# AdaLN block: decay-scan and convolution mixer, top-1 expert feed-forward, gated residuals

A Trainium2 kernel in raw Bass, and a series of changes to it. Each change is traced through the code, then its result is given.

The kernel handles 32 rows of 512 tokens by 256 channels, with 8 experts of width 512, so `DC` = 2, `TT` = 4, `FC` = 4 and `E` = 8. Each compute engine runs a hand-ordered `prologue` followed by `slot(i)` calls that overlap several rows, and every cross-engine dependency is a semaphore count. The prologue also computes the modulation columns, splits the expert weights into high and low parts with `w1_hi` and `w1_lo`, and transposes and combines `W2` with `Wo`. Many buffers serve twice: `rT`, `hid`, `w1_raw` and slots of `xr` hold raw weights before they hold row data. Each PSUM tensor is one full bank, shared in turn by the tensor, scalar and vector engines.

## The inputs

The reference program's inputs, by name, type and shape:

~~~text
L0_attn_x: float32 [32, 512, 256]
L0_attn_decay_logit: float32 [256]
L0_attn_W: float32 [256, 256]
L0_attn_b: float32 [256]
L0_attn_conv_w: float32 [256, 1, 5]
L0_attn_conv_b: float32 [256]
L0_ffn_Wp1: float32 [256, 128]
L0_ffn_bp1: float32 [128]
L0_ffn_Wp2: float32 [128, 8]
L0_ffn_bp2: float32 [8]
L0_ffn_W1: float32 [8, 256, 512]
L0_ffn_b1: float32 [8, 512]
L0_ffn_W2: float32 [8, 512, 256]
L0_ffn_b2: float32 [8, 256]
L0_ffn_Wo: float32 [256, 256]
L0_ffn_bo: float32 [256]
L0_c: float32 [32, 256]
L0_wmod: float32 [256, 1536]
~~~

## The kernel

This version passes the check below. Parts that the changes do not touch are left out, as marked.

~~~python
import concourse.bass as bass
from concourse import mybir
from contextlib import ExitStack
def adaln_attention_ffn_kernel(nc, x, decay_logit, W, b, conv_w, conv_b, Wp1, bp1, Wp2, bp2,
                               W1, b1, W2, b2, Wo, bo, c_in, wmod, out):
    f32 = mybir.dt.float32
    f32r = mybir.dt.float32r
    u32 = mybir.dt.uint32
    ALU = mybir.AluOpType
    ACT = mybir.ActivationFunctionType
    P = 128
    B, T, D = x.shape
    E, _, F = W1.shape
    NAV = Wp1.shape[1]
    TAPS = conv_w.shape[2]
    PAD = (TAPS - 1) // 2
    TT = T // P
    DC = D // P
    FC = F // P
    TPB = 512 // D
    HB = TT // TPB
    NX = 6
    NMOD = 6 * D // 512
    EPS = 1e-5
    ROOT_D = 16.0
    assert ROOT_D * ROOT_D == D
    OUT_SCALE = 0.3
    GATE_MIN = 0.25
    SA, CA, GA, SB, CB, GB = (DC * n for n in range(6))
    GAB = 6 * DC
    MODS = 7 * DC
    UP = DC * F
    DOWN = FC * D
    U_B1 = 2 * UP
    U_BETA = U_B1 + FC
    UPW = U_BETA + DC
# ... lines 37 to 39 left out
    VECS = V_BP1 + 1
    up_table = nc.dram_tensor("up_table", (E, P, UPW), f32, kind="Internal").ap()
    def tok(dram):
        return dram.rearrange("(t p) d -> p t d", p=P)
    with ExitStack() as ctx:
        def sb(name, shape, dt=f32):
            return ctx.enter_context(nc.sbuf_tensor(name, shape, dt))
        def bank(name):
            return ctx.enter_context(nc.psum_tensor(name, [P, 512], f32))
        def sem(name):
            return ctx.enter_context(nc.semaphore(name))
# ... lines 51 to 79 left out
        nmr2 = sb("nmr2", [P, TT])
        xn = sb("xn", [P, TT, D])
        h = sb("h", [P, DC, T + 2 * PAD])
        S = sb("S", [P, DC, T])
        S_hi = sb("S_hi", [P, DC, T], f32r)
        S_lo = sb("S_lo", [P, DC, T], f32r)
        rT = sb("rT", [P, DC, T])
        hid = sb("hid", [P, DC, T])
        hid_hi = sb("hid_hi", [P, 2, DC, T], f32r)
        hid_lo = sb("hid_lo", [P, 2, DC, T], f32r)
        nav = sb("nav", [P, 1])
        top8 = sb("top8", [1, 8])
        sel8 = sb("sel8", [1, 2, 8], u32)
        up_w = sb("up_w", [P, 2, UPW], f32r)
        down_w = sb("down_w", [P, 2, 2, DOWN], f32r)
        gbeta = sb("gbeta", [P, DC])
        g = sb("g", [P, 2, T])
        g_hi = sb("g_hi", [P, FC, T], f32r)
        g_lo = sb("g_lo", [P, FC, T], f32r)
        xn1 = S[:, :, :].rearrange("p c t -> p (c t)").rearrange("p (j d) -> p j d", d=D)
        hid_at = [hid[:, :, :], w1_raw[:, 0]]
        hid_gated = w1_raw[:, 1]
        w_nat = xn[:, 0:DC]
        def flat(n):
            return xr[:, n].rearrange("p t d -> p (t d)")
        wmod_sb = [[g[:, 0], g[:, 1], flat(2)[:, 0:512]], [flat(2)[:, 512:1024], flat(5)[:, 0:512], flat(5)[:, 512:1024]]]
        W2_AT = (3, 4, 5, 3, 4, 5, 4, 5)
        def w2_nat(e):
            return flat(W2_AT[e]).rearrange("p (f d) -> p f d", d=D)
        def nth(at, e):
            return at[:e + 1].count(at[e])
        def w2T(e):
            return w1_raw[:, 0] if e % 2 else g[:, :, :]
        W1_AT = (0, 1, 2, 3, 1, 2, 1, 2)
        def w1_nat(e):
            return (rT[:, :, :], hid[:, :, :], w1_raw[:, 1], flat(2).rearrange("p (c f) -> p c f", f=F))[W1_AT[e]]
        split_room = [t.rearrange("p a b c -> p (a b c)") for t in (hid_hi, hid_lo)]
        split_room += [g_lo.rearrange("p a b -> p (a b)")]
        split_room += [down_w[:, 0].rearrange("p k n -> p (k n)"), down_w[:, 1].rearrange("p k n -> p (k n)"),
                       up_w[:, 0, 0:2 * UP], up_w[:, 1, 0:2 * UP], split_room[2]]
        Y = [bank("Y0"), bank("Y1")]
        TR = [bank("TR0"), bank("TR1")]
        U = [bank("U0"), bank("U1")]
        Q = [bank("Q0"), bank("Q1")]
        s_vecs = sem("s_vecs")
        s_c = sem("s_c")
        s_w = sem("s_w")
        s_wo = sem("s_wo")
        s_wmod = [sem(f"s_wmod{n}") for n in range(NMOD)]
        s_small = sem("s_small")
        s_w1 = [sem(f"s_w1_{n}") for n in range(4)]
        s_w2 = {n: sem(f"s_w2_{n}") for n in (3, 4, 5)}
        s_split_out = [sem(f"s_split_out{k}") for k in range(4)]
        s_params = sem("s_params")
        s_const = sem("s_const")
        s_cT = sem("s_cT")
        s_vecT = sem("s_vecT")
        s_sigmoid = sem("s_sigmoid")
        s_keep = sem("s_keep")
        s_silu = sem("s_silu")
        s_vec_cols = sem("s_vec_cols")
        s_bias = sem("s_bias")
        s_fresh = sem("s_fresh")
        s_mod_mm = sem("s_mod_mm")
        s_mods1 = sem("s_mods1")
        s_mods_read = sem("s_mods_read")
        s_gate = sem("s_gate")
        s_mods = sem("s_mods")
        s_wT = sem("s_wT")
        s_mix_hi = sem("s_mix_hi")
        s_mix_lo = sem("s_mix_lo")
        s_betaT = sem("s_betaT")
# ... lines 152 to 202 left out
        VECS_LOADED = 16 * 7
        SMALL_LOADED = 16 * 4
        CONV_HEAD = 4
        WARM_UP = 14
        CONV_ORDER = sorted(((k, c) for k in range(TAPS) for c in range(DC)), key=lambda kc: DC * kc[0] + (DC + 1) * kc[1])
        def wait(eng, s, v):
            if v > 0:
                eng.wait_ge(s, v)
        def row(r):
            return 0 <= r < B
        def col(n, r):
            return mods[:, n, r:r + 1]
        def g_taken(eng, i, f):
            if f < FC - 1:
                wait(eng, down_step, (FC - 1) * (i - 1) + f + 1 if i else 0)
            else:
                wait(eng, down_done, DC * i)
        block = ctx.enter_context(nc.Block())
        @block.sync
        def _(sp):
            def load_x(r):
                sp.dma_start(xr[:, r % NX], tok(x[r])).then_inc(x_loaded[r % NX], 16)
            def load_w2(e):
                sp.dma_start(w2_nat(e), W2[e].rearrange("(c p) d -> p c d", p=P)).then_inc(s_w2[W2_AT[e]], 16)
            def load_w1(e):
                wait(sp, s_w1_lo, max((k + 1 for k in range(e) if W1_AT[k] == W1_AT[e]), default=0))
                sp.dma_start(w1_nat(e), W1[e].rearrange("(c p) f -> p c f", p=P)).then_inc(s_w1[W1_AT[e]], 16)
            def split_out(e):
                sp.wait_ge(s_w1_lo, e + 1)
                sp.dma_start(up_table[e, :, 0:2 * UP], split_room[e].bitcast(f32)).then_inc(s_split_out[e // 2], 16)
            def rows(v, n):
                return vec_rows[v:v + n, :]
            load_x(0)
            for dst, src in [(rows(V_DECAY, DC), decay_logit.rearrange("(r p) -> r p", p=P)),
                             (rows(V_B, DC), b.rearrange("(r p) -> r p", p=P)),
                             (rows(V_CONV, DC), conv_b.rearrange("(r p) -> r p", p=P)),
                             (rows(V_BO, DC), bo.rearrange("(r p) -> r p", p=P)),
                             (rows(V_B1, E * FC), b1.rearrange("e (r p) -> (e r) p", p=P)),
                             (rows(V_B2, E * DC), b2.rearrange("e (r p) -> (e r) p", p=P)),
                             (rows(V_BP1, 1), bp1.rearrange("(r p) -> r p", p=P))]:
                sp.dma_start(dst, src).then_inc(s_vecs, 16)
            for n in range(NMOD - 1):
                sp.wait_ge(s_wmod[n], 16 * DC)
            load_w1(0)
            sp.dma_start(w_nat, W.rearrange("(c p) d -> p c d", p=P)).then_inc(s_w, 16)
            load_w2(0)
            sp.dma_start(wo[:, :, :], Wo.rearrange("(c p) d -> p c d", p=P)).then_inc(s_wo, 16)
            load_w1(1)
            sp.dma_start(taps[:, :, :], conv_w.rearrange("(c p) o k -> p c (o k)", p=P)).then_inc(s_small, 16)
            load_w2(1)
            load_x(1)
            load_w1(2)
            sp.wait_ge(s_mod_mm, 1)
            load_w2(2)
            load_w1(3)
            split_out(0)
            sp.wait_ge(s_vec_cols, 1)
            sp.dma_start(up_table.rearrange("e p n -> p e n")[:, :, U_B1:U_BETA],
                         vecs[:, V_B1:V_B1 + E * FC].rearrange("p (e f) -> p e f", f=FC)).then_inc(s_params, 16)
            load_w1(4)
            split_out(1)
            load_w1(5)
            split_out(2)
            sp.wait_ge(s_w1_lo, 4)
            load_x(2)
            sp.dma_start(wp1[:, :, :], Wp1.rearrange("(c p) n -> p c n", p=P)).then_inc(s_small, 16)
            sp.dma_start(wp2[:, :], Wp2).then_inc(s_small, 16)
            sp.dma_start(bp2_sb[:, :], bp2.rearrange("(o e) -> o e", o=1)).then_inc(s_small, 16)
            load_w1(6)
            split_out(3)
            sp.wait_ge(s_beta3, DC)
            sp.dma_start(up_table.rearrange("e p n -> p e n")[:, :, U_BETA:UPW], beta3[:, :, :]).then_inc(s_params, 16)
            load_w1(7)
            split_out(4)
# ... lines 277 to 280 left out
            def fetch(r):
# ... lines 282 to 287 left out
                wait(sp, gelu_out, FC * (r - 1))
                wait(sp, gbeta_ready, r - 1)
                wait(sp, down_done, DC * (r - 1))
                sp.wait_ge(sel_ready, r + 1)
                e = sp.value_load(sel8[0:1, par, 0:1], min_val=0, max_val=E - 1)
                sp.dma_start(up_w[:, par].bitcast(f32), up_table[bass.ds(e, 1)].rearrange("o p n -> p (o n)")).then_inc(up_loaded[par], 16)
                if r == 0:
                    sp.wait_ge(s_down_lo, 2 * E)
# ... lines 296 to 315 left out
        def _(pool):
            nc.gpsimd.memset(ident[:, :], 0.0).then_inc(s_const, 1)
            nc.gpsimd.memset(minus_half[:, :], -0.5).then_inc(s_const, 1)
            nc.gpsimd.memset(h[:, :, :], 0.0).then_inc(s_const, 1)
            pool.wait_ge(s_const, 3)
            nc.gpsimd.affine_select(out=ident[:, :], in_=ident[:, :], compare_op=ALU.not_equal, fill=1.0,
                                    base=0, pattern=[[-1, P]], channel_multiplier=1).then_inc(s_const, 1)
            def norm(r, stats_ready, used, st, rstd, nmr, step, ready):
                pool.wait_ge(stats_ready, HB * (r + 1))
                wait(pool, used, TT * r)
                nc.gpsimd.tensor_scalar(rstd[:, :], st[:, :, 2], D * EPS, None, ALU.add).then_inc(step, 1)
                nc.gpsimd.tensor_scalar(nmr[:, :], st[:, :, 1], -1.0, None, ALU.mult)
                pool.wait_ge(step, 2 * r + 1)
                nc.gpsimd.tensor_tensor(rstd[:, :], rstd[:, :], minus_half[:, :], ALU.pow).then_inc(step, 1)
                pool.wait_ge(step, 2 * r + 2)
                nc.gpsimd.tensor_tensor(nmr[:, :], nmr[:, :], rstd[:, :], ALU.mult).then_inc(ready, 1)
            def w1_lo(e):
                pool.wait_ge(s_w1_hi, e + 1)
                room = split_room[e]
                nc.gpsimd.tensor_tensor(room[:, UP:2 * UP], w1_nat(e).rearrange("p c f -> p (c f)"),
                                        room[:, 0:UP].bitcast(f32), ALU.subtract).then_inc(s_w1_lo, 1)
            def g_low(i, f):
                n = FC * i + f
                g_taken(pool, i, f)
                pool.wait_ge(g_hi_ready, n + 1)
                nc.gpsimd.tensor_tensor(g_lo[:, f], g[:, f % 2], g_hi[:, f].bitcast(f32), ALU.subtract).then_inc(g_lo_ready, 1)
            def norm1(r):
                norm(r, stats1_ready, xn1_ready, st1, rstd1, nmr1, rstd1_step, norm1_ready)
            def s_low0(r):
                wait(pool, mix_done, DC * r)
                pool.wait_ge(S_hi_ready, DC * r + 1)
                nc.gpsimd.tensor_tensor(S_lo[:, 0], S[:, 0], S_hi[:, 0].bitcast(f32), ALU.subtract).then_inc(S_lo_ready[0], 1)
            def gates():
                pool.wait_ge(s_mods_read, 1)
                nc.gpsimd.tensor_scalar(gate_sign[:, :, :, :], gate_raw[:, :, :, :], 0.0, 2.0, ALU.is_ge, ALU.mult).then_inc(s_gate, 1)
                pool.wait_ge(s_gate, 1)
                nc.gpsimd.tensor_scalar(gate_sign[:, :, :, :], gate_sign[:, :, :, :], -1.0, None, ALU.add).then_inc(s_gate, 1)
                pool.wait_ge(s_gate, 2)
                nc.gpsimd.tensor_tensor(gate_size[:, :, :, :], gate_raw[:, :, :, :], gate_sign[:, :, :, :], ALU.mult).then_inc(s_gate, 1)
                pool.wait_ge(s_gate, 3)
                nc.gpsimd.tensor_scalar(gate_size[:, :, :, :], gate_size[:, :, :, :], GATE_MIN, None, ALU.max).then_inc(s_gate, 1)
                pool.wait_ge(s_gate, 4)
                for q, m in enumerate((GA, GB)):
                    ins = nc.gpsimd.tensor_tensor(mods[:, m:m + DC], gate_size[:, q], gate_sign[:, q], ALU.mult)
                ins.then_inc(s_gate, 1)
                pool.wait_ge(s_gate, 5)
                pool.wait_ge(s_bias, 1)
                for c in range(DC):
                    ins = nc.gpsimd.tensor_scalar(mods[:, GAB + c], mods[:, GA + c], bias_bc[:, c:c + 1], None, ALU.mult)
                ins.then_inc(s_mods, 1)
            def norm2(r):
                norm(r, stats2_ready, xn2_ready, st2, rstd2, nmr2, rstd2_step, norm2_ready)
            def hid_low(r):
                wait(pool, up_done, FC * (r - 1))
                if r == 0:
                    pool.wait_ge(s_split_out[0], 32)
                for c in range(DC):
                    pool.wait_ge(hid_hi_ready, DC * r + c + 1)
                    nc.gpsimd.tensor_tensor(hid_lo[:, r % 2, c], hid_at[r % 2][:, c], hid_hi[:, r % 2, c].bitcast(f32),
                                            ALU.subtract).then_inc(hid_lo_ready, 1)
            def prologue():
                norm1(0)
                w1_lo(0)
                gates()
                s_low0(0)
                w1_lo(1)
                norm1(1)
                w1_lo(2)
                w1_lo(3)
                s_low0(1)
                w1_lo(4)
                norm2(0)
                w1_lo(5)
                norm1(2)
                w1_lo(6)
                hid_low(0)
                w1_lo(7)
                s_low0(2)
                norm1(3)
            def slot(i):
                if row(i + 1):
                    norm2(i + 1)
                if row(i):
                    g_low(i, 0)
                    g_low(i, 1)
                    wait(pool, hid_gated_ready, DC * i)
                    pool.wait_ge(up_loaded[i % 2], 16 * (i // 2 + 1))
                    nc.gpsimd.tensor_tensor(gbeta[:, :], up_w[:, i % 2, U_BETA:UPW].bitcast(f32), mods[:, GB:GB + DC, i],
                                            ALU.mult).then_inc(gbeta_ready, 1)
                if row(i + 1):
                    hid_low(i + 1)
                if row(i + 4):
                    norm1(i + 4)
                if row(i):
                    g_low(i, 2)
                    g_low(i, 3)
                if row(i + 3):
                    s_low0(i + 3)
# ... lines 414 to 417 left out
        def _(act):
            def load_w2(e):
                act.dma_start(w2_nat(e), W2[e].rearrange("(c p) d -> p c d", p=P)).then_inc(s_w2[W2_AT[e]], 16)
            act.dma_start(c_nat[:, :], c_in).then_inc(s_c, 16)
            for n in range(NMOD):
                for c in range(DC):
                    act.dma_start(wmod_sb[c][n], wmod[c * P:(c + 1) * P, n * 512:(n + 1) * 512]).then_inc(s_wmod[n], 16)
            act.wait_ge(s_cT, 1)
            for c in range(DC):
# ... lines 427 to 431 left out
            def normalise(r, to, rstd, nmr, norm_ready, ready):
                act.wait_ge(norm_ready, r + 1)
                for j in range(TT):
                    nc.scalar.activation(to[:, j], xr[:, r % NX, j], ACT.Identity, bias=nmr[:, j:j + 1],
                                         scale=rstd[:, j:j + 1]).then_inc(ready, 1)
            def w1_hi(e):
                act.wait_ge(s_w1[W1_AT[e]], 16 * nth(W1_AT, e))
                if e == 7:
                    act.wait_ge(s_split_out[1], 32)
                nc.scalar.copy(split_room[e][:, 0:UP], w1_nat(e).rearrange("p c f -> p (c f)")).then_inc(s_w1_hi, 1)
            def w2T_copy(e):
                act.wait_ge(s_w2T_mm, e + 1)
                wait(act, s_comb, 2 * (e - 1))
                for c in range(DC):
                    nc.scalar.copy(w2T(e)[:, c], U[c][:, :]).then_inc(s_w2T, 1)
                nxt = [n for n in range(max(e + 1, 3), E) if W2_AT[n] == W2_AT[e]]
                if nxt and e != 3:
                    load_w2(nxt[0])
            def down_high(e, k):
                act.wait_ge(s_comb, 2 * e + k + 1)
                nc.scalar.activation(down_tab[:, e, 0, k * 512:(k + 1) * 512], Q[k][:, :], ACT.Copy,
                                     scale=OUT_SCALE).then_inc(s_down_hi, 1)
            def mix_high():
                act.wait_ge(s_wT, 1)
                act.wait_ge(s_fresh, 1)
                for c in range(DC):
                    nc.scalar.activation(mix_w[:, 0, c], Y[0][:, c * D:(c + 1) * D], ACT.Copy,
                                         scale=fresh[:, c:c + 1]).then_inc(s_mix_hi, 1)
            def s_high(r, c):
                wait(act, mix_done, DC * r)
                act.wait_ge(S_ready, DC * r + c + 1)
                nc.scalar.copy(S_hi[:, c], S[:, c]).then_inc(S_hi_ready, 1)
            def gelu(i, f):
                n = FC * i + f
                act.wait_ge(up_done, n + 1)
                wait(act, g_lo_ready, n - 1)
                nc.scalar.activation(g[:, f % 2], U[f % 2][:, :], ACT.Gelu,
                                     bias=up_w[:, i % 2, U_B1 + f:U_B1 + f + 1].bitcast(f32)).then_inc(gelu_out, 1)
            def g_high(i, f):
                n = FC * i + f
                act.wait_ge(gelu_out, n + 1)
                g_taken(act, i, f)
                nc.scalar.copy(g_hi[:, f], g[:, f % 2]).then_inc(g_hi_ready, 1)
            def gate1(r):
                wait(act, t4_done, HB * (r - 2))
                if r == 0:
                    act.wait_ge(s_mods, 1)
                    act.wait_ge(s_w1_lo, 1)
                for c in range(DC):
                    act.wait_ge(conv_done, DC * r + c + 1)
                    nc.scalar.activation(rT[:, c], Y[c][:, :], ACT.Identity, bias=col(GAB + c, r),
                                         scale=col(GA + c, r)).then_inc(r1_ready, 1)
            def xn1_of(r):
                for q in S_lo_ready:
                    wait(act, q, r)
                normalise(r, xn1, rstd1, nmr1, norm1_ready, xn1_ready)
            def xn2_of(r):
                if r == 0:
                    act.wait_ge(s_wT, 1)
                wait(act, t3_done, DC * r)
                normalise(r, xn, rstd2, nmr2, norm2_ready, xn2_ready)
            def hid_of(r):
                wait(act, hid_lo_ready, DC * r)
                if r == 0:
                    act.wait_ge(s_w1_lo, 7)
                if r == 1:
                    act.wait_ge(s_comb, 2 * E)
                for c in range(DC):
                    act.wait_ge(t3_done, DC * r + c + 1)
                    nc.scalar.activation(hid_at[r % 2][:, c], TR[c][:, :], ACT.Identity, bias=col(SB + c, r),
                                         scale=col(CB + c, r)).then_inc(hid_ready, 1)
            def hid_high(r):
                wait(act, up_done, FC * (r - 1))
                if r == 0:
                    act.wait_ge(s_split_out[0], 32)
                for c in range(DC):
                    act.wait_ge(hid_ready, DC * r + c + 1)
                    nc.scalar.copy(hid_hi[:, r % 2, c], hid_at[r % 2][:, c]).then_inc(hid_hi_ready, 1)
            def nav_of(r):
                act.wait_ge(r_nav, r + 1)
                nc.scalar.activation(nav[:, :], U[1][:, 0:1], ACT.Gelu, bias=vecs[:, V_BP1:V_BP1 + 1]).then_inc(nav_ready, 1)
            def h_of(r):
                if r == 0:
                    act.wait_ge(s_const, 4)
                    act.wait_ge(s_mods1, 1)
                for c in range(DC):
                    act.wait_ge(t1_done, DC * r + c + 1)
                    wait(act, conv_done, DC * (r - 1) + c + 1)
                    nc.scalar.activation(h[:, c, PAD:PAD + T], TR[c][:, :], ACT.Identity, bias=col(SA + c, r),
                                         scale=col(CA + c, r)).then_inc(h_ready, 1)
            def prologue():
                xn1_of(0)
                w1_hi(0)
                h_of(0)
                w2T_copy(0)
                s_high(0, 0)
                mix_high()
                s_high(0, 1)
                w1_hi(1)
                down_high(0, 0)
                w2T_copy(1)
                down_high(0, 1)
                w1_hi(2)
                xn1_of(1)
                down_high(1, 0)
                w2T_copy(2)
                down_high(1, 1)
                w1_hi(3)
                down_high(2, 0)
                h_of(1)
                w2T_copy(3)
                down_high(2, 1)
                gate1(0)
                w1_hi(4)
                s_high(1, 0)
                s_high(1, 1)
                down_high(3, 0)
                w2T_copy(4)
                down_high(3, 1)
                w1_hi(5)
                down_high(4, 0)
                xn2_of(0)
                w2T_copy(5)
                down_high(4, 1)
                xn1_of(2)
                w1_hi(6)
                down_high(5, 0)
                hid_of(0)
                w2T_copy(6)
                down_high(5, 1)
                h_of(2)
                gate1(1)
                w1_hi(7)
                down_high(6, 0)
                w2T_copy(7)
                down_high(6, 1)
                hid_high(0)
                s_high(2, 0)
                nav_of(0)
                s_high(2, 1)
                down_high(7, 0)
                down_high(7, 1)
            def slot(i):
                if row(i + 3):
                    xn1_of(i + 3)
                if row(i + 1):
                    xn2_of(i + 1)
                if row(i):
                    gelu(i, 0)
                    g_high(i, 0)
                    gelu(i, 1)
                    g_high(i, 1)
                if row(i + 1):
                    hid_of(i + 1)
                    hid_high(i + 1)
                    nav_of(i + 1)
                if row(i + 2):
                    gate1(i + 2)
                if row(i):
                    gelu(i, 2)
                if row(i + 3):
                    h_of(i + 3)
                if row(i):
                    g_high(i, 2)
                if row(i + 3):
                    s_high(i + 3, 0)
                if row(i):
                    gelu(i, 3)
                    g_high(i, 3)
                if row(i + 3):
                    s_high(i + 3, 1)
                if row(i):
                    act.wait_ge(gbeta_ready, i + 1)
                    wait(act, oT_ready, DC * i)
                    if i == 0:
                        act.wait_ge(s_w1_lo, E)
                    for c in range(DC):
                        nc.scalar.activation(hid_gated[:, c], hid_at[i % 2][:, c], ACT.Identity, bias=gbeta[:, c:c + 1],
                                             scale=col(GB + c, i)).then_inc(hid_gated_ready, 1)
            prologue()
            for i in range(B + 1):
                slot(i)
        @block.vector
        def _(dve):
            dve.wait_ge(s_sigmoid, DC)
            for c in range(DC):
                nc.vector.tensor_tensor(silu_cT[:, c], sigmoid_cT[:, c], U[0][:, c * B:(c + 1) * B], ALU.mult).then_inc(s_silu, 1)
            def pair_stats(st, r, k):
                pair = xr[:, r % NX, k * TPB:(k + 1) * TPB].rearrange("p t d -> p d t")
                return nc.vector.bn_stats(st[:, k * TPB:(k + 1) * TPB].rearrange("p t s -> p (t s)"), pair)
            def stats1(r):
                dve.wait_ge(x_loaded[r % NX], 16 * (r // NX + 1))
                wait(dve, norm1_ready, r)
                for k in range(HB):
                    pair_stats(st1, r, k).then_inc(stats1_ready, 1)
            def vec_columns():
                dve.wait_ge(s_vecT, 1)
                nc.vector.tensor_copy(vecs[:, :], U[1][:, 0:VECS]).then_inc(s_vec_cols, 1)
                dve.wait_ge(s_vec_cols, 1)
                nc.vector.tensor_tensor(bias_bc[:, :], vecs[:, V_B:V_B + DC], vecs[:, V_CONV:V_CONV + DC], ALU.add).then_inc(s_bias, 1)
                dve.wait_ge(s_keep, 1)
                nc.vector.tensor_scalar(fresh[:, :], keep[:, :], -1.0, 1.0, ALU.mult, ALU.add).then_inc(s_fresh, 1)
            def mods_setup():
                dve.wait_ge(s_mod_mm, 1)
                view = Y[1][:, 0:6 * DC * B].rearrange("p (m r) -> p m r", r=B)
                nc.vector.tensor_copy(mods[:, SA:SA + DC], view[:, SA:SA + DC])
                nc.vector.tensor_scalar(mods[:, CA:CA + DC], view[:, CA:CA + DC], ROOT_D, ROOT_D, ALU.mult, ALU.add).then_inc(s_mods1, 1)
                for q, m in enumerate((GA, GB)):
                    nc.vector.tensor_copy(gate_raw[:, q], view[:, m:m + DC])
                nc.vector.tensor_copy(mods[:, SB:SB + DC], view[:, SB:SB + DC])
                nc.vector.tensor_scalar(mods[:, CB:CB + DC], view[:, CB:CB + DC], ROOT_D, ROOT_D, ALU.mult, ALU.add).then_inc(s_mods_read, 1)
            def mix_low():
                dve.wait_ge(s_mix_hi, DC)
                for c in range(DC):
                    nc.vector.scalar_tensor_tensor(out=mix_w[:, 1, c], in0=Y[0][:, c * D:(c + 1) * D], scalar=fresh[:, c:c + 1],
                                                   in1=mix_w[:, 0, c].bitcast(f32), op0=ALU.mult, op1=ALU.subtract).then_inc(s_mix_lo, 1)
            def betas():
                dve.wait_ge(s_betaT, 1)
                for c in range(DC):
                    nc.vector.tensor_scalar(beta3[:, :, c], TR[0][:, c * E:(c + 1) * E], vecs[:, V_BO + c:V_BO + c + 1], OUT_SCALE,
                                            ALU.add, ALU.mult).then_inc(s_beta3, 1)
            def down_low(e, k):
                dve.wait_ge(s_down_hi, 2 * e + k + 1)
                nc.vector.scalar_tensor_tensor(out=down_tab[:, e, 1, k * 512:(k + 1) * 512], in0=Q[k][:, :], scalar=OUT_SCALE,
                                               in1=down_tab[:, e, 0, k * 512:(k + 1) * 512].bitcast(f32),
                                               op0=ALU.mult, op1=ALU.subtract).then_inc(s_down_lo, 1)
            def conv(r, first, last):
                for k, c in CONV_ORDER[first:last]:
                    if k == 0:
                        dve.wait_ge(mix_done, DC * r + c + 1)
                    else:
                        dve.wait_ge(conv_step[c], (TAPS - 1) * r + k)
                    ins = nc.vector.scalar_tensor_tensor(out=Y[c][:, :], in0=h[:, c, k:k + T], scalar=taps[:, c, k:k + 1],
                                                         in1=Y[c][:, :], op0=ALU.mult, op1=ALU.add)
                    ins.then_inc(conv_step[c] if k < TAPS - 1 else conv_done, 1)
            def s_low1(r):
                wait(dve, mix_done, DC * r)
                dve.wait_ge(S_hi_ready, DC * r + 2)
                nc.vector.tensor_tensor(S_lo[:, 1], S[:, 1], S_hi[:, 1].bitcast(f32), ALU.subtract).then_inc(S_lo_ready[1], 1)
            def residual1(r, k):
                ts = slice(k * TPB, (k + 1) * TPB)
                dve.wait_ge(t2_done, HB * r + k + 1)
                nc.vector.tensor_tensor(xr[:, r % NX, ts], xr[:, r % NX, ts], TR[k][:, :].rearrange("p (t d) -> p t d", d=D),
                                        ALU.add).then_inc(x1_ready, 1)
                if k == 0:
                    wait(dve, norm2_ready, r)
                dve.wait_ge(x1_ready, HB * r + k + 1)
                pair_stats(st2, r, k).then_inc(stats2_ready, 1)
            def router(r):
                dve.wait_ge(r_logits, r + 1)
                nc.vector.max(top8[:, :], U[1][0:1, 8:8 + E]).then_inc(top_ready, 1)
                dve.wait_ge(top_ready, r + 1)
                nc.vector.max_index(sel8[:, r % 2], top8[:, :], U[1][0:1, 8:8 + E]).then_inc(sel_ready, 1)
            def scan(r, c):
                dve.wait_ge(t1_done, DC * (r + 1))
                dve.wait_ge(h_ready, DC * r + c + 1)
                nc.vector.tensor_tensor_scan(S[:, c], keep[:, c:c + 1].to_broadcast([P, T]), h[:, c, PAD:PAD + T],
                                             0.0, ALU.mult, ALU.add).then_inc(S_ready, 1)
            def prologue():
                stats1(0)
                vec_columns()
                mods_setup()
                scan(0, 0)
                scan(0, 1)
                mix_low()
                s_low1(0)
                stats1(1)
                down_low(0, 0)
                betas()
                down_low(0, 1)
                dve.wait_ge(s_small, 16)
                conv(0, 0, 6)
                down_low(1, 0)
                conv(0, 6, 9)
                down_low(1, 1)
                conv(0, 9, 10)
                scan(1, 0)
                down_low(2, 0)
                scan(1, 1)
                down_low(2, 1)
                s_low1(1)
                residual1(0, 0)
                down_low(3, 0)
                residual1(0, 1)
                down_low(3, 1)
                conv(1, 0, 3)
                down_low(4, 0)
                conv(1, 3, 6)
                stats1(2)
                down_low(4, 1)
                conv(1, 6, 10)
                down_low(5, 0)
                down_low(5, 1)
                scan(2, 0)
                scan(2, 1)
                down_low(6, 0)
                down_low(6, 1)
                router(0)
                s_low1(2)
                stats1(3)
                residual1(1, 0)
                down_low(7, 0)
                residual1(1, 1)
                down_low(7, 1)
            def slot(i):
                if row(i - 1):
                    r = i - 1
                    dve.wait_ge(t2_done, HB * min(r + 3, B))
                    for c in range(DC):
                        dve.wait_ge(hid_gated_ready, DC * r + c + 1)
                        dve.wait_ge(down_done, DC * r + c + 1)
                        nc.vector.scalar_tensor_tensor(out=rT[:, c], in0=Q[c][:, :], scalar=col(GB + c, r), in1=hid_gated[:, c],
                                                       op0=ALU.mult, op1=ALU.add).then_inc(oT_ready, 1)
                if row(i + 2):
                    conv(i + 2, 0, CONV_HEAD)
                if row(i - 1):
                    r = i - 1
                    for k in range(HB):
                        ts = slice(k * TPB, (k + 1) * TPB)
                        dve.wait_ge(t4_done, HB * r + k + 1)
                        nc.vector.tensor_tensor(xr[:, r % NX, ts], xr[:, r % NX, ts], Q[k][:, :].rearrange("p (t d) -> p t d", d=D),
                                                ALU.add).then_inc(o_ready, 1)
                if row(i + 2):
                    conv(i + 2, CONV_HEAD, TAPS * DC)
                if row(i + 4):
                    stats1(i + 4)
                if row(i + 1):
                    router(i + 1)
                if row(i + 3):
                    scan(i + 3, 0)
                    scan(i + 3, 1)
                if row(i + 2):
                    residual1(i + 2, 0)
                if row(i + 3):
                    s_low1(i + 3)
                if row(i + 2):
                    residual1(i + 2, 1)
# ... lines 769 to 772 left out
        def _(pe):
            mm = nc.tensor.matmul
            def w2_transposes(e):
                pe.wait_ge(s_w2[W2_AT[e]], 16 * nth(W2_AT, e))
                wait(pe, s_w2T, DC * e)
                for c in range(DC):
                    for f in range(FC):
                        ins = nc.tensor.transpose(U[c][:, f * P:(f + 1) * P], w2_nat(e)[:, f, c * P:(c + 1) * P], ident[:, :])
                ins.then_inc(s_w2T_mm, 1)
# ... lines 782 to 789 left out
            def vec_transpose():
                pe.wait_ge(s_vecs, VECS_LOADED)
                nc.tensor.transpose(U[1][:, 0:VECS], vec_rows[:, :], ident[0:VECS, 0:VECS]).then_inc(s_vecT, 1)
            def modulation(n):
                pe.wait_ge(s_wmod[n], 16 * DC)
                for j in range(512 // P):
                    m = n * (512 // P) + j
                    for c in range(DC):
                        ins = mm(Y[1][:, m * B:(m + 1) * B], wmod_sb[c][n][:, j * P:(j + 1) * P], silu_cT[:, c], start=(c == 0), stop=(c == DC - 1))
                return ins
            def w_transposes():
                pe.wait_ge(s_w, 16)
                for d in range(DC):
                    for e in range(DC):
                        ins = nc.tensor.transpose(Y[0][:, d * D + e * P:d * D + (e + 1) * P], w_nat[:, e, d * P:(d + 1) * P], ident[:, :])
                ins.then_inc(s_wT, 1)
            def betas():
                pe.wait_ge(h_ready, DC)
                pe.wait_ge(s_wo, 16)
                b2_view = vecs[:, V_B2:V_B2 + E * DC].rearrange("p (e c) -> p e c", c=DC)
                for d in range(DC):
                    for c in range(DC):
                        ins = mm(TR[0][:, d * E:(d + 1) * E], wo[:, c, d * P:(d + 1) * P], b2_view[:, :, c], start=(c == 0), stop=(c == DC - 1))
                ins.then_inc(s_betaT, 1)
# ... lines 814 to 823 left out
            def mix(r):
                if r == 0:
                    pe.wait_ge(s_mix_hi, DC)
                    pe.wait_ge(s_mix_lo, DC)
                    pe.wait_ge(s_mods_read, 1)
# ... lines 829 to 839 left out
            def up(i, f, parts=range(DC)):
                par, n = i % 2, FC * i + f
                if f == 0:
                    pe.wait_ge(up_loaded[par], 16 * (i // 2 + 1))
                    pe.wait_ge(hid_lo_ready, DC * (i + 1))
                if f == 1:
# ... lines 846 to 874 left out
            def to_tokens(dst, src, done):
                for k in range(HB):
# ... lines 877 to 880 left out
                    ins.then_inc(done, 1)
            def to_channels(r, xn, ready, done):
                for c in range(DC):
                    for j in range(TT):
# ... lines 885 to 897 left out
            def router_logits(r):
                pe.wait_ge(nav_ready, r + 1)
                mm(U[1][0:1, 8:8 + E], nav[:, :], wp2[:, :], start=True, stop=False)
                mm(U[1][0:1, 8:8 + E], ident[0:1, 0:1], bp2_sb[:, :], start=False, stop=True).then_inc(r_logits, 1)
            def back_to_tokens(r):
                pe.wait_ge(h_ready, DC * min(r + 2, B))
                pe.wait_ge(r1_ready, DC * (r + 1))
                to_tokens(TR, rT, t2_done)
            def prologue():
                modulation(0)
                vec_transpose()
                modulation(1)
                modulation(2).then_inc(s_mod_mm, 1)
                to_channels(0, xn1, xn1_ready, t1_done)
                pe.wait_ge(s_vec_cols, 1)
                w2_transposes(0)
                w_transposes()
                betas()
                comb(0, 0)
                w2_transposes(1)
                comb(0, 1)
                mix(0)
                comb(1, 0)
                w2_transposes(2)
                comb(1, 1)
                pe.wait_ge(s_beta3, DC)
                to_channels(1, xn1, xn1_ready, t1_done)
                comb(2, 0)
                w2_transposes(3)
                comb(2, 1)
                comb(3, 0)
                w2_transposes(4)
                back_to_tokens(0)
                comb(3, 1)
                mix(1)
                comb(4, 0)
                w2_transposes(5)
                comb(4, 1)
                to_channels(0, xn, xn2_ready, t3_done)
                comb(5, 0)
                w2_transposes(6)
                comb(5, 1)
                pe.wait_ge(hid_ready, DC)
                to_channels(2, xn1, xn1_ready, t1_done)
                comb(6, 0)
                w2_transposes(7)
                comb(6, 1)
                router_nav(0)
                comb(7, 0)
                router_logits(0)
                back_to_tokens(1)
                comb(7, 1)
            def slot(i):
                if row(i + 2):
                    mix(i + 2)
                if row(i - 1):
                    pe.wait_ge(oT_ready, DC * i)
                    to_tokens(Q, rT, t4_done)
                if row(i):
                    up(i, 0)
                    up(i, 1)
                if row(i + 1):
                    to_channels(i + 1, xn, xn2_ready, t3_done)
                if row(i):
                    down(i, 0)
                    up(i, 2, (0,))
                if row(i + 1):
                    router_nav(i + 1)
                if row(i):
                    up(i, 2, (1,))
                if row(i + 3):
                    to_channels(i + 3, xn1, xn1_ready, t1_done)
                if row(i + 1):
                    router_logits(i + 1)
                if row(i):
                    down(i, 1)
                    up(i, 3)
                if row(i + 2):
                    back_to_tokens(i + 2)
                if row(i):
                    down(i, 2)
                    down(i, 3)
# ... lines 980 to 982 left out
_INS = ['L0_attn_x', 'L0_attn_decay_logit', 'L0_attn_W', 'L0_attn_b', 'L0_attn_conv_w', 'L0_attn_conv_b',
        'L0_ffn_Wp1', 'L0_ffn_bp1', 'L0_ffn_Wp2', 'L0_ffn_bp2', 'L0_ffn_W1', 'L0_ffn_b1', 'L0_ffn_W2', 'L0_ffn_b2',
        'L0_ffn_Wo', 'L0_ffn_bo', 'L0_c', 'L0_wmod']
_OUTS = [((32, 512, 256), 'float32')]
def kernel(**inputs):
# ... lines 988 to 993 left out
    for name in _INS:
        a = _np.ascontiguousarray(inputs[name])
        arrays[f"in_{name}_dram"] = a
        args.append(nc.dram_tensor(f"in_{name}_dram", a.shape, _mybir.dt.from_np(a.dtype), kind="ExternalInput").ap())
    for i, (shape, dtype) in enumerate(_OUTS):
        dt = _mybir.dt.from_np(_np.dtype(dtype))
        args.append(nc.dram_tensor(f"out_{i}_dram", shape, dt, kind="ExternalOutput").ap())
# ... lines 1001 to 1005 left out
~~~

## The check

Each version is built for the chip and then run in the instruction-level simulator with its race detector on. The run must end, and the outputs must be finite and agree with the reference within bounds. A version can fail by a data race (a PSUM bank conflict among them), a semaphore race, a deadlock, NaN or inf, wrong values, a read of memory that it has not written, or a refusal by the build. The simulator fills memory that was never written with NaN and refuses most reads of bytes that still belong to an earlier tile.

## Change 1, to the kernel above

~~~diff
--- before.py
+++ after.py
@@ -493,7 +493,7 @@
             def hid_of(r):
                 wait(act, hid_lo_ready, DC * r)
                 if r == 0:
-                    act.wait_ge(s_w1_lo, 7)
+                    act.wait_ge(s_w1_lo, 6)
                 if r == 1:
                     act.wait_ge(s_comb, 2 * E)
                 for c in range(DC):
@@ -510,6 +510,14 @@
             def nav_of(r):
                 act.wait_ge(r_nav, r + 1)
                 nc.scalar.activation(nav[:, :], U[1][:, 0:1], ACT.Gelu, bias=vecs[:, V_BP1:V_BP1 + 1]).then_inc(nav_ready, 1)
+            def gate2(r):
+                act.wait_ge(gbeta_ready, r + 1)
+                wait(act, oT_ready, DC * r)
+                if r == 0:
+                    act.wait_ge(s_w1_lo, 7)
+                for c in range(DC):
+                    nc.scalar.activation(hid_gated[:, c], hid_at[r % 2][:, c], ACT.Identity, bias=gbeta[:, c:c + 1],
+                                         scale=col(GB + c, r)).then_inc(hid_gated_ready, 1)
             def h_of(r):
                 if r == 0:
                     act.wait_ge(s_const, 4)
@@ -520,10 +528,14 @@
                     nc.scalar.activation(h[:, c, PAD:PAD + T], TR[c][:, :], ACT.Identity, bias=col(SA + c, r),
                                          scale=col(CA + c, r)).then_inc(h_ready, 1)
             def prologue():
+                w1_hi(0)
+                w2T_copy(0)
+                w1_hi(1)
                 xn1_of(0)
-                w1_hi(0)
+                down_high(0, 0)
                 h_of(0)
-                w2T_copy(0)
+                w2T_copy(1)
+                down_high(0, 1)
                 s_high(0, 0)
                 mix_high()
                 s_high(0, 1)
@@ -641,8 +653,8 @@
                 nc.vector.tensor_copy(mods[:, SB:SB + DC], view[:, SB:SB + DC])
                 nc.vector.tensor_scalar(mods[:, CB:CB + DC], view[:, CB:CB + DC], ROOT_D, ROOT_D, ALU.mult, ALU.add).then_inc(s_mods_read, 1)
             def mix_low():
-                dve.wait_ge(s_mix_hi, DC)
-                for c in range(DC):
+                for c in range(DC):
+                    dve.wait_ge(s_mix_hi, c + 1)
                     nc.vector.scalar_tensor_tensor(out=mix_w[:, 1, c], in0=Y[0][:, c * D:(c + 1) * D], scalar=fresh[:, c:c + 1],
                                                    in1=mix_w[:, 0, c].bitcast(f32), op0=ALU.mult, op1=ALU.subtract).then_inc(s_mix_lo, 1)
             def betas():
~~~

The change lowers `hid_of(0)`'s wait to 6, defines `gate2`, makes `mix_low` wait per `c`, and moves or adds calls at the head of the scalar engine's `prologue`. Two things are to be checked: whether `w2T_copy(0)` ahead of `xn1_of(0)` can be satisfied by the tensor engine's order, and whether `w1_lo(6)` has finished reading `hid` before `hid_of(0)` writes it.

The scalar `prologue` now begins with `w1_hi(0)`, `w2T_copy(0)`, `w1_hi(1)`, `xn1_of(0)`. `w2T_copy(0)` opens with `act.wait_ge(s_w2T_mm, e + 1)`, a wait for 1. That increment hangs on the last transpose of `w2_transposes(0)`. The tensor engine's `prologue` calls `to_channels(0, xn1, xn1_ready, t1_done)` ahead of it, with `xn1_ready` as its `ready`. `xn1_ready` is incremented by `normalise`, `TT` = 4 times, from `xn1_of(0)`, the fourth scalar call.

The circle closes. The scalar engine waits for `s_w2T_mm`, which is 0; the tensor engine stands at `to_channels(0, ...)` with `xn1_ready` at 0; `xn1_of(0)` is queued behind the scalar wait.

`W1_AT[6]` is 1, so `w1_lo(6)` reads `hid` and gives the seventh increment of `s_w1_lo`. A wait for 6 reaches no further than `w1_lo(5)`, leaving the write in `hid_of(0)` unordered. `mix_low` at `c` = 0 also reads bank `Y[0]` beside the second read in `mix_high`. Both faults need scalar calls placed after `w2T_copy(0)`, so the deadlock is met first.

Verdict: it deadlocks.

Result: the version deadlocked.

~~~text
DeadlockException: Deadlock detected!
simulate(): machine quiescent with 25 timeline(s) still parked — deadlock:
  core 0 I-1159: parked on SemWait { wait: SyncWait { sync_type: semaphore, id: 165, ant_name: Some("S_hi_ready"), wait_mode: sem_ge_imm, wait_value: Some(1), wait_reg: None }, receive_overhead_ns: 35 }
  core 0 I-1161: parked on DeviceAcquire { device: Engine { engine: Pool, component: WAIT_STAGE }, role: OTHER, parts: DeviceParts { mask: 65535, mode: 0 } }
  core 0 I-1163: parked on DeviceAcquire { device: Engine { engine: Pool, component: WAIT_STAGE }, role: OTHER, parts: DeviceParts { mask: 65535, mode: 0 } }
  core 0 I-2423: parked on SemWait { wait: SyncWait { sync_type: semaphore, id: 141, ant_name: Some("s_w2T_mm"), wait_mode: sem_ge_imm, wait_value: Some(1), wait_reg: None }, receive_overhead_ns: 8 }
[cut]
~~~

## Change 2, to the kernel above

~~~diff
--- before.py
+++ after.py
@@ -363,6 +363,11 @@
                 for c in range(DC):
                     ins = nc.gpsimd.tensor_scalar(mods[:, GAB + c], mods[:, GA + c], bias_bc[:, c:c + 1], None, ALU.mult)
                 ins.then_inc(s_mods, 1)
+            def gate_beta(r):
+                wait(pool, hid_gated_ready, DC * r)
+                pool.wait_ge(up_loaded[r % 2], 16 * (r // 2 + 1))
+                nc.gpsimd.tensor_tensor(gbeta[:, :], up_w[:, r % 2, U_BETA:UPW].bitcast(f32), mods[:, GB:GB + DC, r],
+                                        ALU.mult).then_inc(gbeta_ready, 1)
             def norm2(r):
                 norm(r, stats2_ready, xn2_ready, st2, rstd2, nmr2, rstd2_step, norm2_ready)
             def hid_low(r):
@@ -376,21 +381,21 @@
             def prologue():
                 norm1(0)
                 w1_lo(0)
+                w1_lo(1)
                 gates()
                 s_low0(0)
-                w1_lo(1)
                 norm1(1)
                 w1_lo(2)
                 w1_lo(3)
+                w1_lo(4)
+                w1_lo(5)
                 s_low0(1)
-                w1_lo(4)
+                norm1(2)
                 norm2(0)
-                w1_lo(5)
-                norm1(2)
                 w1_lo(6)
-                hid_low(0)
                 w1_lo(7)
                 s_low0(2)
+                hid_low(0)
                 norm1(3)
             def slot(i):
                 if row(i + 1):
~~~

The change defines `gate_beta` and reorders the GpSimd `prologue`, moving several `w1_lo` calls and `norm1(2)` earlier and `hid_low(0)` later. Two things are to be checked: whether the scalar engine can reach `w1_hi(5)` without the `S_lo` half from `s_low0(1)`, and whether `w1_hi(7)` and `s_high(2, 0)` can complete without anything that `hid_low(0)` produces.

On the GpSimd queue `w1_lo(5)` now precedes `s_low0(1)` and waits for `s_w1_hi` at 6, which `w1_hi(5)` gives. The last scalar wait ahead of `w1_hi(5)` is in `down_high(3, 1)`, for `s_comb` at 8. `comb(3, 1)` is the eighth `comb` call and precedes `mix(1)`, the call for which `s_low0(1)` prepares its half. `s_high(1, 0)` waits for `mix_done` at 2, row 0's mix. `w1_hi(5)` is reached, and `s_low0(1)` follows. `w1_lo(1)`, now ahead of `gates()`, needs `w1_hi(1)`, which the scalar engine reaches without a wait on `gates()` or `s_low0(0)`. `norm1(2)` ahead of `norm2(0)` needs `stats1(2)`, which stands before `down_low(4, 1)`; `down_low(4, 0)` before it needs `down_high(4, 0)`, which precedes `xn2_of(0)`.

`w1_lo(7)` and `s_low0(2)` wait for `w1_hi(7)` and `s_high(2, 0)`; `hid_low(0)` produces `hid_lo_ready`. `hid_of(0)` waits for `DC * 0`, which `wait` skips, and `hid_high(0)` waits for `s_split_out[0]` and `hid_ready`. The printed waits for `hid_lo_ready` at 2 are in `up(0, 0)` and `hid_of(1)`, both slot calls after the prologue. `hid` itself is rewritten by `hid_of(2)`, which waits for 4, so the later `hid_low(0)` still reads row 0.

Verdict: it passes the check.

Result: the version passed the check.

## Change 3, to the kernel above

~~~diff
--- before.py
+++ after.py
@@ -110,9 +110,10 @@
             return at[:e + 1].count(at[e])
         def w2T(e):
             return w1_raw[:, 0] if e % 2 else g[:, :, :]
-        W1_AT = (0, 1, 2, 3, 1, 2, 1, 2)
+        W1_AT = (0, 1, 2, 0, 3, 1, 2, 4)
         def w1_nat(e):
-            return (rT[:, :, :], hid[:, :, :], w1_raw[:, 1], flat(2).rearrange("p (c f) -> p c f", f=F))[W1_AT[e]]
+            return (rT[:, :, :], hid[:, :, :], w1_raw[:, 1], xn[:, :, :].rearrange("p j d -> p (j d)").rearrange("p (c f) -> p c f", f=F),
+                    flat(3).rearrange("p (c f) -> p c f", f=F))[W1_AT[e]]
         split_room = [t.rearrange("p a b c -> p (a b c)") for t in (hid_hi, hid_lo)]
         split_room += [g_lo.rearrange("p a b -> p (a b)")]
         split_room += [down_w[:, 0].rearrange("p k n -> p (k n)"), down_w[:, 1].rearrange("p k n -> p (k n)"),
@@ -126,8 +127,9 @@
         s_w = sem("s_w")
         s_wo = sem("s_wo")
         s_wmod = [sem(f"s_wmod{n}") for n in range(NMOD)]
+        s_taps = sem("s_taps")
         s_small = sem("s_small")
-        s_w1 = [sem(f"s_w1_{n}") for n in range(4)]
+        s_w1 = [sem(f"s_w1_{n}") for n in range(5)]
         s_w2 = {n: sem(f"s_w2_{n}") for n in (3, 4, 5)}
         s_split_out = [sem(f"s_split_out{k}") for k in range(4)]
         s_params = sem("s_params")
~~~

The change gives `W1_AT` five places, with `xn` and `flat(3)` as places 3 and 4, enlarges `s_w1` to match, and declares `s_taps`. Two things are to be checked: whether `w_transposes` has finished reading `w_nat` before `load_w1(4)` writes `xn`, and whether `w1_lo(3)` has finished reading `rT` before `gate1(0)` writes it.

`W1_AT[4]` is now 3 and no earlier entry is 3, so in `load_w1(4)` the `max(..., default=0)` gives 0 and `wait` emits nothing. The DMA writes all of `xn`, and `w_nat` is `xn[:, 0:DC]`. Ahead of it the sync queue has waited for `s_mod_mm`, `s_w1_lo` and `s_vec_cols`, each at 1. These come from `modulation(2)`, from `w1_lo(0)` behind `w1_hi(0)`, and from the vector copy behind `vec_transpose`. On the tensor queue `w_transposes` stands after `modulation(2)`, `to_channels(0, ...)` and `w2_transposes(0)`. Its end is signalled by `s_wT`, which none of the three carries. The DMA may overwrite `w_nat` with `W1[4]` while the transposes still read it.

`W1_AT[3]` is 0, so `w1_lo(3)` reads `rT` and gives the fourth increment of `s_w1_lo`. `gate1(0)` waits for 1, and for `s_mods` from `gates()`, which precedes `w1_lo(3)` on GpSimd. That write is unordered too. It is met later, because `gate1(0)` stands behind `mix_high`, which waits for `s_wT`, and `load_w1(4)` does not.

Verdict: it fails with a data race.

Result: the version failed with a data race.

~~~text
RaceCondition: Single-core race (core 0)
WRITE(xn) without proper synchronization with prior op READ(xn) which is PE instruction #58, but this WRITE is only synchronized with PE instructions through #41. The current op is SDMA packets on HWDGE queue of SP (qSPDynamicHW) engines 0,1,2,3,4,5,6,7,8,9,10,11,12,13,14,15 (#21 on engine 0).
Prior Instruction I-6687 :  PE Matmult wait:S[s_w]>=16 out=[dt.float32@Y0_set:[[512, 128], [1, 128]]] in=[dt.float32@ident_set:[[128, 128], [1, 128]], dt.float32@xn_set:[[1024, 128], [1, 128]]] start_tensor_calc=True stop_tensor_calc=True is_transpose=True tile_size=(128, 128) tile_position=(0, 0) 
[cut]
~~~

## Change 4, to the kernel above

~~~diff
--- before.py
+++ after.py
@@ -102,7 +102,7 @@
         w_nat = xn[:, 0:DC]
         def flat(n):
             return xr[:, n].rearrange("p t d -> p (t d)")
-        wmod_sb = [[g[:, 0], g[:, 1], flat(2)[:, 0:512]], [flat(2)[:, 512:1024], flat(5)[:, 0:512], flat(5)[:, 512:1024]]]
+        wmod_sb = [[hid[:, 0], hid[:, 1], g[:, 0]], [g[:, 1], flat(5)[:, 0:512], flat(5)[:, 512:1024]]]
         W2_AT = (3, 4, 5, 3, 4, 5, 4, 5)
         def w2_nat(e):
             return flat(W2_AT[e]).rearrange("p (f d) -> p f d", d=D)
~~~

The change moves the staging places of `wmod_sb` so that they use `hid`, `g` and `flat(5)`, and no longer `flat(2)`. Two things are to be checked: whether every `modulation` read of a `g` half comes before `w2T_copy(0)` writes `g`, and whether every `modulation` read of `hid` comes before `load_w1(1)` writes it.

`wmod_sb[c][n]` now puts `g[:, 1]` under `modulation(0)` and `g[:, 0]` under `modulation(2)`. `w2T(0)` is `g[:, :, :]`, and `w2T_copy(0)` waits for `s_w2T_mm` at 1, given by the last transpose of `w2_transposes(0)`. All three `modulation` calls precede that call on the tensor queue. The Trainium skill, "TensorE: Matmul & The Clock Gate", states that matmuls start and complete in program order, so both halves of `g` have been read before the copy.

`hid[:, 0]` and `hid[:, 1]` are read by the `c` = 0 matmuls of `modulation(0)` and `modulation(1)`. `W1_AT[1]` is 1, so `load_w1(1)` writes all of `hid`; no earlier entry is 1, so its own wait is for 0 and is skipped. Before it the sync queue waits for `s_wmod[0]` and `s_wmod[1]` at `16 * DC` = 32. Those counts say that the `wmod` loads have landed, and nothing about the matmuls that read them. `sp.wait_ge(s_mod_mm, 1)`, which follows the last `modulation`, stands only after `load_w1(2)`. The DMA of `W1[1]` can therefore replace the modulation weights while `modulation(0)` reads them.

Verdict: it fails with a data race.

Result: the version failed with a data race.

~~~text
RaceCondition: Single-core race (core 0)
WRITE(hid) without proper synchronization with prior op READ(hid) which is PE instruction #17, but this WRITE is only synchronized with PE instructions through #0. The current op is SDMA packets on HWDGE queue of SP (qSPDynamicHW) engines 0,1,2,3,4,5,6,7,8,9,10,11,12,13,14,15 (#12 on engine 0).
Prior Instruction I-6637 :  PE Matmult wait:S[s_wmod0]>=32 out=[dt.float32@Y1_set:[[512, 128], [1, 32]]] in=[dt.float32@silu_cT_set:[[64, 128], [1, 32]], dt.float32@hid_set:[[1024, 128], [1, 128]]] start_tensor_calc=True stop_tensor_calc=False tile_size=(128, 128) tile_position=(0, 0) 
[cut]
~~~

## Change 5, to the kernel above

~~~diff
--- before.py
+++ after.py
@@ -476,7 +476,6 @@
                 wait(act, t4_done, HB * (r - 2))
                 if r == 0:
                     act.wait_ge(s_mods, 1)
-                    act.wait_ge(s_w1_lo, 1)
                 for c in range(DC):
                     act.wait_ge(conv_done, DC * r + c + 1)
                     nc.scalar.activation(rT[:, c], Y[c][:, :], ACT.Identity, bias=col(GAB + c, r),
~~~

The change removes the wait on `s_w1_lo` from the first call of `gate1`, leaving the waits on `s_mods` and `conv_done` before it writes `rT`. Two things are to be checked: whether the remaining waits imply that `w1_lo(0)` has finished reading `rT`, and whether every other use of `rT` as `w1_nat(0)`, `w1_hi(0)` included, is over by then.

`w1_lo(0)` reads `rT` as `w1_nat(0)` on GpSimd. The GpSimd `prologue` runs `norm1(0)`, `w1_lo(0)`, `gates()` in that order, and the last instruction of `gates()` carries `ins.then_inc(s_mods, 1)`. `gate1(0)` still has `act.wait_ge(s_mods, 1)`. The Trainium skill, "GPSIMD Engine Reference", states that a core starts the next instruction once it has finished its share of the one before, and that an instruction completes when all eight cores have. When `s_mods` reaches 1, every core has passed through its share of `w1_lo(0)`, reads included. The wait for `s_mods` covers the removed one.

`W1_AT` holds 0 only at index 0, so `rT` stages `W1[0]` and no other expert. The DMA of `load_w1(0)` is awaited in full by `w1_hi(0)`, at `s_w1[0]` = 16. `w1_hi(0)` reads `rT` and increments `s_w1_hi` on completion, and `w1_lo(0)` waits for that at 1 before it starts. Load, high read and low read thus form one chain that ends in `s_mods`, so `gate1(0)` writes a free `rT`.

Verdict: it passes the check.

Result: the version passed the check.
